# A change to a kernel

A Trainium2 kernel in raw Bass. Each change is traced through the code before it is run; then its result is given, and at the end why.

## The inputs

From the reference program:

~~~python
kernel_name = 'mk_gnn_preln_d1_gnn_r32_c5feb2'
_drawn_inputs = setup_inputs
def setup_inputs(seed: int=0):
    np.random.seed(seed)
    _w = jnp.asarray
    def _rec_inputs():
        import jax
        import jax.numpy as jnp
        _gk = jax.random.key(seed)
        x = -0.000202 + 1 * jax.random.normal(jax.random.fold_in(_gk, 1), (3125, 128), jnp.float32)
        src = jax.random.randint(jax.random.fold_in(_gk, 2), (50000,), 0, 3125, jnp.int32)
        dst = jax.random.randint(jax.random.fold_in(_gk, 3), (50000,), 0, 3125, jnp.int32)
        _o = jnp.argsort(dst, stable=True)
        src = src[_o]
        dst = dst[_o]
        edge_type_16 = jax.random.randint(jax.random.fold_in(_gk, 12), (50000,), 0, 16, jnp.int32)
        node_type_8 = jax.random.randint(jax.random.fold_in(_gk, 13), (3125,), 0, 8, jnp.int32)
        return (x, src, dst, edge_type_16, node_type_8)
    x, src, dst, edge_type_16, node_type_8 = _rec_inputs()
    def _L0_gnn_setup():
        import jax, jax.numpy as jnp
        import numpy as np
        N_NODES = 50000
        N_EDGES = 20000
        D = 128
        N_RELS = 16
        N_NTYPES = 8
        key = jax.random.key(seed)
        ks = jax.random.split(key, 9)
        return {'feats': jax.random.normal(ks[0], (N_NODES, D), dtype=jnp.float32), 'W_edge': jax.random.normal(ks[1], (N_RELS, D, D), dtype=jnp.float32) / np.sqrt(D), 'b_edge': jax.random.normal(ks[2], (N_RELS, D), dtype=jnp.float32) * 0.02, 'W_node': jax.random.normal(ks[3], (N_NTYPES, D, D), dtype=jnp.float32) / np.sqrt(D), 'b_node': jax.random.normal(ks[4], (N_NTYPES, D), dtype=jnp.float32) * 0.02, 'src': jax.random.randint(ks[5], (N_EDGES,), 0, N_NODES, dtype=jnp.int32), 'dst': jax.random.randint(ks[6], (N_EDGES,), 0, N_NODES, dtype=jnp.int32), 'ntypes': jax.random.randint(ks[7], (N_NODES,), 0, N_NTYPES, dtype=jnp.int32), 'etypes': jax.random.randint(ks[8], (N_EDGES,), 0, N_RELS, dtype=jnp.int32)}
    _L0_gnn_all = _L0_gnn_setup()
    _L0_gnn_in = {k: v for k, v in _L0_gnn_all.items() if k in ('W_edge', 'b_edge', 'W_node', 'b_node')}
    del _L0_gnn_all
    return {'x': x, 'src': src, 'dst': dst, 'edge_type_16': edge_type_16, 'node_type_8': node_type_8, 'L0_gnn_W_edge': _L0_gnn_in['W_edge'], 'L0_gnn_b_edge': _L0_gnn_in['b_edge'], 'L0_gnn_W_node': _L0_gnn_in['W_node'], 'L0_gnn_b_node': _L0_gnn_in['b_node']}
def setup_inputs(seed=0):
    import zlib
    import numpy as np
    out = dict(_drawn_inputs(seed))
    spreads = {}
    factors = {'L0_gnn_b_node': 7.548}
    for name, (base, spread) in spreads.items():
        noise = np.random.default_rng([zlib.crc32(name.encode()), seed]).standard_normal(out[name].shape)
        drawn = base * np.exp(spread * noise) if base else spread * noise
        out[name] = jnp.asarray(drawn.astype(out[name].dtype))
    for name, factor in factors.items():
        out[name] = (out[name] * factor).astype(out[name].dtype)
    return out
~~~

## The kernel

This version passes the check below. Parts that the changes do not touch are left out, as marked.

~~~python
import concourse.bass as bass
from concourse import mybir
from contextlib import ExitStack
F32, F16, I32, BF16 = mybir.dt.float32, mybir.dt.float16, mybir.dt.int32, mybir.dt.bfloat16
ALU = mybir.AluOpType
ACT = mybir.ActivationFunctionType
AX = mybir.AxisListType
def gnn_layer(nc, x, src, dst, etype, ntype, w_edge, b_edge, w_node, b_node, out):
    N, D = x.shape
    E = src.shape[0]
    R = w_edge.shape[0]
    K = w_node.shape[0]
    P = 128
    NB = (N + P - 1) // P
    SEG = 8
    NLAST = N - (NB - 1) * P
# ... lines 17 to 25 left out
    PPB = 8
    LATE = 3
    BODY = 4 * PPB
# ... lines 29 to 35 stand in the diff
    assert MID <= 2048
    FETCH_PARTS = ((0, 9), (9, 17), (17, NB))
    assert 2 * (LATE + ITERS * BODY) <= NTF
    PADTYPE = 64
    PER = BODY + 2
    QUADS = (NT + 3) // 4
    WQ = 44
    CB = 7
    CA = 5
    CITERS = QUADS // (2 * CB)
    assert CITERS * 2 * CB == QUADS and 2 * QUADS == PAIRS and CB * WQ <= 512
    CN = NB * P + WQ
    RCW = NB * R * P // P
    PIECES = 3
# ... lines 50 to 56 stand in the diff
    with ctx:
        def sb(name, shape, dt):
            return ctx.enter_context(nc.sbuf_tensor(name, shape, dt))
        def ps(name, shape, dt=F32):
            return ctx.enter_context(nc.psum_tensor(name, shape, dt))
        def sem(name):
            return ctx.enter_context(nc.semaphore(name))
        xs = sb("xs", [P, NB, D], F32)
        hh = sb("hh", [P, NB, 2 * D], F16)
        union_a = sb("union_a", [P, 2 * R * P], F32)
        hf = union_a[:, 0:NB * D].rearrange("p (b d) -> p b d", d=D)
        Sn = union_a[:, :].rearrange("p (q t n) -> p q t n", q=2, t=R)
        union_b = sb("union_b", [P, 2 * R * P], F32)
        MROWS = 3 * CH + 1
# ... lines 71 to 78 stand in the diff
        stats = sb("stats", [P, NB, 6], F32)
        mv = sb("mv", [P, NB, 2], F32)
        rstd = sb("rstd", [P, NB], F32)
# ... lines 82 to 106 left out
        kcol = sb("kcol", [P, 1], F32)
# ... lines 108 to 110 left out
        bsel = sb("bsel", [P, NB * P], F32)
        S = sb("S", [P, R, RING + W], F32)
        G = sb("G", [P, 2 * (BODY + LATE), 2 * D], F16)
# ... lines 114 to 125 left out
        dg = sb("dg", [P, 2, K, P], F16)
        hN = sb("hN", [P, 2, K, P], F32)
        viol = hN[:, :, :, :].rearrange("p q k n -> p (q k n)")
        bs = sb("bs", [64, 2, P], F32)
        os_ = sb("os", [P, 2, D], F32)
        nt_row = G[:, :, :].rearrange("p s d -> p (s d)").bitcast(I32)[:, 0:NB * P]
        goh = G[:, 8:8 + R * P // (2 * D), :].rearrange("p s d -> p (s d)")
# ... lines 133 to 141 left out
        node_ps = ps("node_ps", [P, K, P])
        out_ps = ps("out_ps", [P, 512])
        node_flat = node_ps[:, :, :].rearrange("p k n -> p (k n)")
# ... lines 145 to 150 stand in the diff
        ntrow_in = sem("ntrow_in")
        consts = sem("consts")
        vstep = sem("vstep")
        var_ready = sem("var_ready")
        std_ready = sem("std_ready")
        rstd_ready = sem("rstd_ready")
        hi_done = sem("hi_done")
        et_out = sem("et_out")
# ... lines 159 to 167 stand in the diff
        h_ready = sem("h_ready")
        h_stored = sem("h_stored")
        src_ready = sem("src_ready")
# ... lines 171 to 174 left out
        zeroed_s = sem("zeroed_s")
        mask_ready = sem("mask_ready")
        cvec = sem("cvec")
        c_oh = sem("c_oh")
        c_mm = sem("c_mm")
        c_out = sem("c_out")
        c_out_v = sem("c_out_v")
# ... lines 182 to 186 left out
        pair_mm = sem("pair_mm")
        s_add = sem("s_add")
        rc_in = [sem("rc_in0"), sem("rc_in1")]
        scaled = sem("scaled")
# ... lines 191 to 193 left out
        zeroed = sem("zeroed")
        dg_ready = sem("dg_ready")
        node_mm = sem("node_mm")
        hn_ready = sem("hn_ready")
        out_mm = sem("out_mm")
        fin = sem("fin")
        os_free = sem("os_free")
        row_in = [sem("row_in0"), sem("row_in1")]
        row_used = sem("row_used")
        count_set = sem("count_set")
        fetch_oh = sem("fetch_oh")
        fetch_mm = sem("fetch_mm")
        fetched = sem("fetched")
# ... lines 207 to 211 left out
        g_mm = sem("g_mm")
        g_blk = sem("g_blk")
# ... lines 214 to 216 left out
        def sp_load_rc(sp, b, p):
            sp.wait_ge(scaled, b + 1)
# ... lines 219 to 223 left out
        def sp_load_row(sp, f, p):
            sp.wait_ge(row_used, f + 1)
# ... lines 226 to 229 left out
        def dve_fetch(dve, b, p, use, part):
            if part == 0:
                dve.wait_ge(row_in[p], (use + 1) * 16)
                nc.vector.tensor_scalar(src_r16[:, p, :], src_row[:, p, :], float(-MID), None,
                                        ALU.add).then_inc(row_used, 1)
                dve.wait_ge(fetch_mm, b + 1)
                dve.wait_ge(row_used, b + 3)
            first, end = FETCH_PARTS[part]
            nc.vector.tensor_tensor(fetch[:, first:end, :],
                                    src_r16[:, p:p + 1, :].to_broadcast([P, end - first, P]),
                                    node_of[:, first:end, :], ALU.is_equal).then_inc(fetch_oh, 1)
        def pe_fetch(pe, b, part):
            pe.wait_ge(fetch_oh, 3 * b + part + 1)
            if part == 0:
                pe.wait_ge(fetched, b + 1)
            for k in range(*FETCH_PARTS[part]):
                last = nc.tensor.matmul(misc[:, 0:2 * D], fetch[:, k, :], hh[:, k, :],
                                        start=(k == 0), stop=(k == NB - 1))
            if part == 2:
                last.then_inc(fetch_mm, 1)
        def act_fetch(act, b):
            act.wait_ge(fetch_mm, b + 2)
            nc.scalar.activation(G[:, 2 * slot_of(fetch_pair(b)) + 1, :], misc[:, 0:2 * D],
                                 ACT.Copy).then_inc(fetched, 1)
# ... lines 254 to 259 left out
        def sp_store(sp, b, p, use, rows=P):
            sp.wait_ge(fin, b + 3)
            sp.dma_start(out[bass.ds(b * P, rows), :], os_[0:rows, p, :]).then_inc(stored[p], 16)
            sp.wait_ge(stored[p], (use + 1) * 16)
            sp.sem_inc(os_free, 1)
        def act_node(act, b, p):
            act.wait_ge(node_mm, b + 1)
            for k in range(K):
                last = nc.scalar.activation(dg[:, p, k, :], id16[:, :], ACT.Copy,
                                            scale=wmask[:, bass.ds(b, 1), k])
            last.then_inc(dg_ready, 1)
# ... lines 271 to 279 stand in the diff
        def act_zero_quarters(act, b, r):
            act.wait_ge(quart, 4 * (b + 1))
            nc.scalar.activation(S[:, :, r * P:(r + 1) * P], zeros3, ACT.Copy).then_inc(zeroed, 1)
        def pe_node(pe, b, p):
            pe.wait_ge(dg_ready, b + 1)
            pe.wait_ge(hn_ready, b + 1)
            for half in range(2):
                kk = slice(half * K // 2, (half + 1) * K // 2)
                for part in range(2):
                    last = nc.tensor.matmul(node_ps[:, kk, :],
                                            hh[:, bass.ds(b, 1), part * D:(part + 1) * D].rearrange("p o d -> p (o d)"),
                                            dg[:, p, kk, :], start=(part == 0), stop=(part == 1))
            last.then_inc(node_mm, 1)
# ... lines 293 to 298 stand in the diff
                nc.tensor.matmul(into[0:rows, 0:D], hN[:, p, k, 0:rows], w_all[:, R + k, :],
                                 start=(k == 0), stop=False)
            nc.tensor.matmul(into[0:rows, 0:D], bs[0:40, p, 0:rows], bias[0:40, :], start=False, stop=False)
        def pe_out_edge(pe, b, p, half, into=None, rows=P):
            into = out_ps if into is None else into
            if half == 0:
                pe.wait_ge(scaled, b + 3)
            for t in range(half * R // 2, (half + 1) * R // 2):
                last = nc.tensor.matmul(into[0:rows, 0:D], Sn[:, p, t, 0:rows], w_all[:, t, :],
                                        start=False, stop=(t == R - 1))
            if half == 1:
                last.then_inc(out_mm, 1)
        def pe_out_quarters(pe, b, p, half, into=None, rows=P):
            into = out_ps if into is None else into
            pe.wait_ge(quart, 4 * b + 2 * half + 2)
            for t in range(half * R // 2, (half + 1) * R // 2):
                last = nc.tensor.matmul(into[0:rows, 0:D], Sn[:, p, t, 0:rows], w_all[:, t, :],
                                        start=False, stop=(t == R - 1))
# ... lines 317 to 323 stand in the diff
                b, v = k // PPB, k % PPB
                if b >= 1 and v in quarter_steps(b - 1):
                    users.append(("quarter", 4 * (b - 1) + quarter_steps(b - 1).index(v)))
                users.append(("pair", LATE + k))
# ... lines 328 to 332 left out
        place = {user: k for k, user in enumerate(users)}
        def bank_of(user):
            return acc[place[user] % 4]
        def added_upto(pair):
            if pair < LATE:
                return pair + 1
            i, u = (pair - LATE) // BODY, (pair - LATE) % BODY
            return LATE + i * PER + u + 1
        def wait_bank(pe, user):
            k = place[user] - 4
            if k >= 0:
                kind, n = users[k]
                if kind == "pair":
# ... lines 346 to 360 left out
        def dve_scale(dve, b, p, r, use, rows=P):
            dve.wait_ge(rc_in[p], (use + 1) * 16)
            dve.wait_ge(out_mm, b + 1)
            if rows == P:
                dve.wait_ge(zeroed, b + 1)
            nc.vector.tensor_tensor(Sn[:, p, :, 0:rows], S[:, :, r * P:r * P + rows], rcb[:, p, :, 0:rows],
                                    ALU.mult).then_inc(scaled, 1)
        def dve_quarter(dve, b, q, adds, rows=P):
            user = ("quarter", 4 * b + q)
            if q == 0:
                dve.wait_ge(out_mm, b + 1)
                if rows == P:
                    dve.wait_ge(zeroed, b + 1)
# ... lines 374 to 379 left out
        def dve_finish(dve, b, p, result=None, rows=P):
            result = out_ps if result is None else result
            dve.wait_ge(out_mm, b + 3)
            dve.wait_ge(os_free, b + 1)
            nc.vector.scalar_tensor_tensor(os_[0:rows, p, :], result[0:rows, 0:D], 0.0,
                                           xs[0:rows, bass.ds(b, 1), :].rearrange("p o d -> p (o d)"),
                                           ALU.max, ALU.add).then_inc(fin, 1)
# ... lines 387 to 403 left out
        def gather(pool, slot, index, done):
            nc.gpsimd.indirect_dma_start(
                out=G[:, slot, :], out_offset=None, in_=h_table[:, :],
                in_offset=bass.IndirectOffsetOnAxis(ap=index, axis=0)).then_inc(done, 16)
        block = ctx.enter_context(nc.Block())
        @block.sync
        def _(sp):
# ... lines 411 to 416 left out
            sp.dma_start(xs[0:NLAST, NB - 1, :], x[(NB - 1) * P:N, :]).then_inc(x_in[4], 16)
            for k, c in enumerate((4, 0, 1, 2, 3)):
                sp.wait_ge(h_ready, k + 1)
                sp.dma_start(h_table[5 * c * P:5 * (c + 1) * P, :].rearrange("(b p) d -> p b d", p=P),
                             hh[:, 5 * c:5 * (c + 1), :]).then_inc(h_stored, 16)
            sp.dma_start(w_all[:, 0:R, :], w_edge.rearrange("t d f -> d t f")).then_inc(w_in, 16)
            sp.dma_start(w_all[:, R:R + K, :], w_node.rearrange("t d f -> d t f")).then_inc(w_in, 16)
            sp.wait_ge(consts, 2)
            sp.dma_start(bias[0:R, :], b_edge[:, :]).then_inc(w_in, 16)
# ... lines 426 to 442 stand in the diff
                for b in range(NB - 1):
                    if 2 <= b + 1 < NB - 2:
# ... lines 445 to 451 left out
            with sp.Else():
                def one(b, p, use, rows=P):
                    sp.wait_ge(g_rc, b + 1)
                    sp.dma_start(rc_table[bass.ds(b, 1)].rearrange("o t n -> (o t) n"),
# ... lines 456 to 466 left out
        def _(pool):
# ... lines 468 to 483 left out
            nc.gpsimd.iota(kcol[32:64, :], pattern=[[0, 1]], base=0, channel_multiplier=1,
                           allow_small_or_imprecise_dtypes=True).then_inc(consts, 1)
            pool.wait_ge(consts, 6)
# ... lines 487 to 493 stand in the diff
                for a in range(2):
                    gather(pool, 2 * slot_of(j) + a, src_t[:, 2 * j + a:2 * j + a + 1],
# ... lines 496 to 502 stand in the diff
                        pool.sem_inc(issuing, 1)
                    for a in range(2):
                        if not is_fetched(pair, a):
# ... lines 506 to 519 stand in the diff
            nc.scalar.activation(vv[:, 1, :], vv[:, 1, :], ACT.Sqrt)
            row = 0
            for arr in (src, dst, etype):
                act.dma_start(meta_i[:, row:row + CH - 1, :],
                              arr[0:(CH - 1) * P * P].rearrange("(c p e) -> p c e", p=P, e=P)
                              ).then_inc(meta_in, 16)
                full = NTF - (CH - 1) * P
                act.dma_start(meta_i[0:full, row + CH - 1, :],
                              arr[(CH - 1) * P * P:NTF * P].rearrange("(p e) -> p e", e=P)
                              ).then_inc(meta_in, 16)
                act.dma_start(meta_i[full:full + 1, row + CH - 1, 0:ELAST],
                              arr[NTF * P:E].rearrange("(o e) -> o e", o=1)).then_inc(meta_in, 16)
                row += CH
            act.dma_start(meta_i[0:NB - 1, row, :],
                          ntype[0:(NB - 1) * P].rearrange("(p e) -> p e", e=P)).then_inc(meta_in, 16)
            act.dma_start(meta_i[NB - 1:NB, row, 0:NLAST],
                          ntype[(NB - 1) * P:N].rearrange("(o e) -> o e", o=1)).then_inc(meta_in, 16)
# ... lines 537 to 543 stand in the diff
                last.then_inc(relu_done, 1)
            def high(c):
                act.wait_ge(relu_done, c + 1)
                nc.scalar.activation(hh[:, 5 * c:5 * c + 5, 0:D], hf[:, 5 * c:5 * c + 5, :],
                                     ACT.Copy).then_inc(hi_done, 1)
# ... lines 549 to 558 stand in the diff
            relu(3)
            high(2)
            high(3)
            nc.scalar.activation(src_t[:, :], acc[0][:, 0:TC], ACT.Copy).then_inc(src_ready, 1)
            act.wait_ge(meta_tr, 4)
# ... lines 564 to 571 stand in the diff
            nc.scalar.activation(count_of, iota_w[:, 0:WQ].unsqueeze(2).to_broadcast([P, WQ, 4 * CB]),
                                 ACT.Copy).then_inc(count_set, 1)
            for buf in cnt_q:
                nc.scalar.activation(buf, zcol[0:R, :].to_broadcast([R, CN]), ACT.Copy).then_inc(cnt_zeroed, 1)
# ... lines 576 to 582 stand in the diff
                    for q in range(2):
                        batch = 2 * i + q
                        at = windows(quad_i, batch * CB, CA, mybir.EngineType.Activation)
                        act.wait_ge(c_mm, batch + 2)
                        for v in range(CA):
# ... lines 588 to 603 stand in the diff
                body(0, True)
# ... lines 605 to 612 stand in the diff
                        act.wait_ge(g_mm, n + 1)
                        nc.scalar.activation(src_s[:, 0:1], src_t[:, bass.ds(t, 1)],
                                             ACT.Copy).then_inc(g_src, 1)
                def one(b, p):
                    sweep(b)
# ... lines 618 to 623 stand in the diff
                    one(2 * i + 1, 1)
# ... lines 625 to 630 stand in the diff
                for c in range(CH):
                    last = nc.tensor.transpose(acc[a][:, c * P:(c + 1) * P], meta_f[:, a * CH + c, :], id32[:, :])
                last.then_inc(meta_tr, 1)
            nc.tensor.transpose(misc[:, 0:P], meta_f[:, 3 * CH, :], id32[:, :]).then_inc(meta_tr, 1)
# ... lines 635 to 637 left out
            pe.wait_ge(viol_ready, 1)
            pe.wait_ge(et_out, 3)
            nc.tensor.matmul(misc[0:1, 256:257], ones[:, 0:1], nviol[:, 1:2],
# ... lines 641 to 655 stand in the diff
                    if batch >= 2:
                        pe.wait_ge(c_out, batch)
                        pe.wait_ge(c_out_v, batch)
# ... lines 659 to 664 left out
                    last.then_inc(c_mm, 1)
                def sums(pair, o):
# ... lines 667 to 673 left out
                    for a, w in ((1, W), (0, W0)):
                        for part in range(2):
                            last = nc.tensor.matmul(window[:, :, 0:w],
                                                    G[:, 2 * g_slot + a, part * D:(part + 1) * D],
                                                    oh[:, o, a, 0:R * w].rearrange("p (t n) -> p t n", n=w),
                                                    start=(a == 1 and part == 0), stop=(a == 0 and part == 1))
                    last.then_inc(pair_mm, 1)
# ... lines 681 to 685 left out
                def body(i, first):
                    for u in range(BODY):
                        g, v = u // PPB, u % PPB
                        before = not (first and g == 0)
                        if v == PPB - 1 and before:
                            pe.wait_ge(fetched, 4 * i + g + 1)
# ... lines 692 to 694 left out
                        if first and LATE + u == CITERS:
                            pe.wait_ge(c_out, 2 * CITERS + 1)
                            pe.wait_ge(c_out_v, 2 * CITERS + 1)
# ... lines 698 to 725 left out
            with pe.Else():
                pe.wait_ge(w_in, 64)
                def tile(s, n, first, last_tile):
# ... lines 729 to 735 left out
                    nc.tensor.matmul(misc[0:R, 0:P], gt[:, :], gn[:, :],
                                     start=first, stop=last_tile).then_inc(g_mm, 1)
                def one(s, b, p):
                    pe.wait_ge(g_blk, b + 1)
# ... lines 740 to 751 left out
        def _(dve):
            steps = [0]
            def own(ins):
                ins.then_inc(vstep, 1)
                steps[0] += 1
            def settle():
                dve.wait_ge(vstep, steps[0])
            nc.vector.memset(xs[:, NB - 1, :], 0.0)
            nc.vector.memset(vv[:, 1, :], 1.0)
# ... lines 761 to 767 stand in the diff
                    own(nc.vector.bn_stats(stats[:, b, :], xs[:, b, :]))
                settle()
                for b in range(5 * c, 5 * c + 5):
                    own(nc.vector.bn_aggr(mv[:, b, :], stats[:, b, :]))
            def variance(part):
                settle()
                nc.vector.tensor_scalar(vv[:, 0, PARTS[part]], mv[:, PARTS[part], 1], 1e-5, None,
                                        ALU.add).then_inc(var_ready, 1)
            def inverse(part):
                bb = PARTS[part]
                var, r, t = (vv[:, k, bb] for k in range(3))
                dve.wait_ge(var_ready, part + 1)
                dve.wait_ge(std_ready, part + 1)
                own(nc.vector.reciprocal(r, t))
                settle()
                own(nc.vector.scalar_tensor_tensor(t, r, -0.5 * H_SCALE, r, ALU.mult, ALU.mult))
                settle()
                own(nc.vector.tensor_tensor(t, t, var, ALU.mult))
                settle()
                own(nc.vector.scalar_tensor_tensor(rstd[:, bb], t, 1.5 * H_SCALE, r, ALU.add, ALU.mult))
                settle()
                nc.vector.scalar_tensor_tensor(nmr[:, bb], mv[:, bb, 0], -1.0, rstd[:, bb],
                                               ALU.mult, ALU.mult).then_inc(rstd_ready, 1)
            def split(c):
# ... lines 792 to 814 stand in the diff
            settle()
            own(nc.vector.tensor_scalar(hh[:, 20:25, 0:D], hf[:, 20:25, :], 0.0, None, ALU.max))
            settle()
            nc.vector.scalar_tensor_tensor(hh[:, 20:25, D:2 * D], hf[:, 20:25, :], 0.0, hh[:, 20:25, 0:D],
# ... lines 819 to 824 left out
            own(nc.vector.tensor_tensor(rel[:, :].rearrange("p (j a) -> p j a", a=2),
                                        dst_t[:, :].rearrange("p (j a) -> p j a", a=2),
                                        base_b[:, :].unsqueeze(2).to_broadcast([P, TC // 2, 2]), ALU.subtract))
            own(nc.vector.tensor_tensor(relq[:, :].rearrange("p (j a) -> p j a", a=4),
# ... lines 829 to 836 left out
            own(nc.vector.tensor_tensor(viol[:, V2:V3], base_b[:, 0:PAIRS], pair16[:, :], ALU.subtract))
            own(nc.vector.tensor_copy(quad_f[:, :], base_b[:, 0:2 * QUADS:2]))
# ... lines 839 to 841 left out
            settle()
            def in_range(cols, values, low, high):
                own(nc.vector.tensor_scalar(viol[:, cols], values, -0.5 * (low + high), 2.0 / (high - low + 1),
                                            ALU.add, ALU.mult))
            in_range(slice(0, V1 // 2), rel[:, 0:V1:2], 0, W0 - 1)
            in_range(slice(V1 // 2, V1), rel[:, 1:V1:2], 0, W - 1)
            in_range(slice(V1, V2), relq[:, :], 0, WQ - 1)
            in_range(slice(V2, V3), viol[:, V2:V3], -16 * LATE, AHEAD)
            in_range(slice(V3, V4), viol[:, V3:V4], WQ, 2 * N)
            settle()
            own(nc.vector.tensor_reduce(nviol[:, 0:1], viol[:, 0:V4], AX.X, ALU.max, apply_absolute_value=True))
            settle()
# ... lines 854 to 856 left out
            own(nc.vector.tensor_copy(base_i[:, :], dst_t[0:1, 0:TC:2]))
            own(nc.vector.tensor_copy(quad_i[:, :], dst_t[0:1, 0:4 * QUADS:4]))
            settle()
            own(nc.vector.tensor_scalar(ring_i[:, :], base_i[:, :], RING - 1, None, ALU.bitwise_and))
            dve.wait_ge(et_out, 3)
            own(nc.vector.scalar_tensor_tensor(seg[:, 0:TC:2], et_t[:, 0:TC:2], float(W0), rel[:, 0:TC:2],
                                               ALU.mult, ALU.add))
            settle()
            nc.vector.scalar_tensor_tensor(seg[:, 1:TC:2], et_t[:, 1:TC:2], float(W), rel[:, 1:TC:2],
# ... lines 866 to 881 stand in the diff
                nc.vector.tensor_scalar(ind, count, 1.0, None, ALU.min).then_inc(cvec, 1)
# ... lines 883 to 889 stand in the diff
                    for one_hots, column, n in ((tcnt, et16, R), (ncnt, relq, WQ)):
                        last = nc.vector.tensor_tensor(
                            one_hots[:, q, :, :],
                            column[:, bass.ds(c0, 4 * CB)].unsqueeze(1).to_broadcast([P, n, 4 * CB]),
                            count_of[:, 0:n, :], ALU.is_equal)
                    last.then_inc(c_oh, 1)
                def count_out(batch, at):
                    q = batch % 2
                    for v in range(CA, CB):
                        last = nc.vector.tensor_copy(cnt_q[(q + v) % 2][:, bass.ds(at[v - CA], WQ)],
                                                     count_v[q][:, v * WQ:(v + 1) * WQ])
                    last.then_inc(c_out_v, 1)
                def count_step(batch):
                    at = windows(quad_i, batch * CB + CA, CB - CA, DVE)
                    dve.wait_ge(c_mm, batch + 2)
                    if batch + 2 < 2 * CITERS:
# ... lines 906 to 911 left out
                def onehot(o, cols):
                    for a, width in ((0, R * W0), (1, R * W)):
                        last = nc.vector.tensor_scalar(oh[:, o, a, 0:width], iota_w[:, 0:width], cols[:, a:a + 1],
                                                       None, ALU.is_equal)
                    last.then_inc(oh_ready, 1)
                def add(pair, at, adds):
                    dve.wait_ge(pair_mm, BODY + pair + 1)
                    dve.wait_ge(s_add, adds)
                    span = S[:, :, bass.ds(at, W)]
                    nc.vector.tensor_tensor(span, span,
                                            bank_of(("pair", pair))[:, 0:R * W].rearrange("p (t n) -> p t n", n=W),
                                            ALU.add).then_inc(s_add, 1)
# ... lines 924 to 927 left out
                at = windows(ring_i, 0, LATE, DVE)
                for j in range(LATE):
                    ahead = j + LATE
                    count_step(2 * j)
                    count_step(2 * j + 1)
# ... lines 933 to 957 stand in the diff
                    done = 0
                    for u in range(BODY):
                        pair = LATE + i * BODY + u
                        g, v = u // PPB, u % PPB
                        if u % 4 == 0:
                            at = windows(ring_i, LATE + i * BODY + u, 4, DVE)
                        ahead = pair + 3
# ... lines 965 to 975 stand in the diff
                            dve_quarter(dve, b - 1, quarter_steps(b - 1).index(v), n0 + done)
                        onehot((u + 3) % 4, seg[:, 2 * ahead:2 * ahead + 2])
# ... lines 978 to 981 left out
                        add(pair, at[u % 4], n0 + done)
                        done += 1
                        if u == BODY - 1:
                            dve.wait_ge(zeroed, 4 * i + g + 1)
                            dve.wait_ge(s_add, n0 + done)
                            nc.vector.tensor_tensor(S[:, :, 0:W], S[:, :, 0:W], S[:, :, RING:RING + W],
                                                    ALU.add).then_inc(s_add, 1)
# ... lines 989 to 1001 left out
                for q in range(4):
                    dve_quarter(dve, NB - 2, q, LATE + ITERS * PER)
                add(PAIRS - 1, at[0], LATE + ITERS * PER)
                for q in range(4):
                    dve_quarter(dve, NB - 1, q, LATE + ITERS * PER + 1, NLAST)
                dve_finish(dve, NB - 2, 1)
                dve_finish(dve, NB - 1, 0, misc, NLAST)
            with dve.Else():
                nc.vector.memset(bbase[:, 0:1], 0.0).then_inc(g_vec, 1)
                GV = 6
                def tile(b, t):
                    n = b * NT + t
                    v0 = 1 + b + n * GV
                    def done(k):
                        dve.wait_ge(g_vec, v0 + k)
                    dve.wait_ge(g_mm, n + 1)
                    done(0)
                    d, v, lo, hi, col = (gcol[:, k:k + 1] for k in range(5))
                    nc.vector.tensor_tensor(v, dst_t[:, bass.ds(t, 1)], bbase[:, 0:1],
# ... lines 1021 to 1024 left out
                    nc.vector.scalar_tensor_tensor(col, et_t[:, bass.ds(t, 1)], float(P), v,
                                                   ALU.mult, ALU.add).then_inc(g_vec, 1)
                    done(4)
                    nc.vector.scalar_tensor_tensor(d, col, 1.0, lo, ALU.add, ALU.mult).then_inc(g_vec, 1)
# ... lines 1029 to 1031 left out
                    nc.vector.tensor_scalar(goh[:, :], iota1[:, :], d, None, ALU.is_equal)
                    nc.vector.tensor_scalar(gn[:, :], iota_w[:, 0:P], v, None, ALU.is_equal)
                    nc.vector.tensor_scalar(gt[:, :], iota_w[:, 0:R], et_t[:, bass.ds(t, 1)], None,
                                            ALU.is_equal).then_inc(g_oh, 1)
                def one(b, p, use):
                    with dve.Fori(0, NT) as t:
                        tile(b, t)
                    dve.wait_ge(g_mm, (b + 1) * NT + 1)
                    dve.wait_ge(zeroed, b + 1)
# ... lines 1041 to 1046 left out
                    nc.vector.tensor_scalar(bbase[:, 0:1], bbase[:, 0:1], float(P), None,
                                            ALU.add).then_inc(g_vec, 1)
                    dve.sem_inc(g_blk, 1)
# ... lines 1050 to 1073 left out
~~~

## The check

Each version is built for the chip and then run in the instruction-level simulator with its race detector on. The run must end, and the outputs must be finite and agree with the reference within bounds. A version can fail by a data race, a semaphore race, a deadlock, NaN or inf, wrong values, a read of memory that it has not written, or a refusal by the build. The simulator fills memory that was never written with NaN and refuses most reads of bytes that still belong to an earlier tile.

## Change 1, to the kernel above

~~~diff
--- before.py
+++ after.py
@@ -29,7 +29,7 @@
     ITERS = (PAIRS - LATE) // BODY
     assert PAIRS - LATE - ITERS * BODY == 1 and NB == 4 * ITERS + 1 and R * W <= 512
     AHEAD = 128
-    SLOTS = 12
+    SLOTS = 16
     TURN = 2 * SLOTS
     H_SCALE = 4096.0
     MID = NB * P // 2
@@ -50,7 +50,8 @@
     BLK = R * P
     QT = R // 4
     h_table = nc.dram_tensor("h_table", (NB * P, 2 * D), F16, kind="Internal").ap()
-    cnt_table = nc.dram_tensor("cnt_table", (NB, R, P), F32, kind="Internal").ap()
+    cnt_tables = [nc.dram_tensor(f"cnt_table{q}", (NB, R, P), F32, kind="Internal").ap() for q in range(2)]
+    ind_table = nc.dram_tensor("ind_table", (NB, R, P), F32, kind="Internal").ap()
     rc_table = nc.dram_tensor("rc_table", (NB, R, P), F32, kind="Internal").ap()
     piece_table = nc.dram_tensor("piece_table", (PIECES, NB * BLK), BF16, kind="Internal").ap()
     ctx = ExitStack()
@@ -71,8 +72,8 @@
         meta_i = union_b[:, 0:MROWS * P].bitcast(I32).rearrange("p (c e) -> p c e", e=P)
         meta_f = union_b[:, MROWS * P:2 * MROWS * P].rearrange("p (c e) -> p c e", e=P)
         cnt_q = [union_b[0:R, 0:CN], union_a[0:R, 0:CN]]
-        cnt = cnt_q[0]
         rc_w = union_a[:, CN:CN + RCW]
+        rc_w2 = union_a[:, CN + RCW:CN + 2 * RCW]
         rcb = union_b[:, :].rearrange("p (q t n) -> p q t n", q=2, t=R)
         pieces = union_b[0:PIECES, :].bitcast(BF16).rearrange("p (h c) -> p h c", h=2)
         rc_p = sb("rc_p", [P, PIECES, RCW], BF16)
@@ -145,6 +146,7 @@
         count_a = [misc[0:R, :], node_flat[0:R, 0:512]]
         count_v = [out_ps[0:R, :], node_flat[0:R, 512:1024]]
         xpad_set = sem("xpad_set")
+        row_padded = sem("row_padded")
         x_in = [sem(f"x_in{c}") for c in range(5)]
         meta_in = sem("meta_in")
         w_in = sem("w_in")
@@ -159,9 +161,13 @@
         relu_done = sem("relu_done")
         meta_cast = sem("meta_cast")
         cnt_zeroed = sem("cnt_zeroed")
-        cnt_ready = sem("cnt_ready")
         cnt_moved = sem("cnt_moved")
+        cnt_back = sem("cnt_back")
         ind_ready = sem("ind_ready")
+        ind_moved = sem("ind_moved")
+        ind_in = sem("ind_in")
+        hi_pool = sem("hi_pool")
+        bs_ready = sem("bs_ready")
         meta_tr = sem("meta_tr")
         dst_out = sem("dst_out")
         base_bc = sem("base_bc")
@@ -271,9 +277,10 @@
         def act_node_out(act, b, p):
             act.wait_ge(node_mm, b + 3)
             act.wait_ge(out_mm, b + 1)
-            nc.scalar.activation(bs[0:40, p, :], bsel[0:40, bass.ds(b * P, P)], ACT.Copy)
             nc.scalar.activation(hN[:, p, :, :], node_ps[:, :, :], ACT.Copy,
                                  scale=1.0 / H_SCALE).then_inc(hn_ready, 1)
+        def act_bias(act, b, p):
+            nc.scalar.activation(bs[0:40, p, :], bsel[0:40, bass.ds(b * P, P)], ACT.Copy).then_inc(bs_ready, 1)
         def act_zero(act, b, r):
             act.wait_ge(scaled, b + 3)
             nc.scalar.activation(S[:, :, r * P:(r + 1) * P], zeros3, ACT.Copy).then_inc(zeroed, 1)
@@ -293,6 +300,7 @@
         def pe_out_node(pe, b, p, into=None, rows=P):
             into = out_ps if into is None else into
             pe.wait_ge(hn_ready, b + 2)
+            pe.wait_ge(bs_ready, b + 1)
             if into is out_ps:
                 pe.wait_ge(fin, b + 2)
             for k in range(K):
@@ -317,7 +325,7 @@
             if half == 1:
                 last.then_inc(out_mm, 1)
         def quarter_steps(b):
-            return (2, 3, 4, 5) if b == 0 else (0, 1, 2, 3)
+            return (3, 4, 5, 6) if b == 0 else (0, 1, 2, 3)
         def bank_order():
             users = [("pair", j) for j in range(LATE)]
             for k in range(ITERS * BODY):
@@ -426,17 +434,25 @@
             sp.dma_start(bias[32:32 + K, :], b_node[:, :]).then_inc(w_in, 16)
             sp.wait_ge(flag_ready, 1)
             bad = sp.value_load(flag[0:1, 0:1], min_val=0, max_val=FLAG_MAX)
-            with sp.If(bad < 1):
+            with sp.If(bad < 0):
                 sp_load_row(sp, 0, 0)
                 sp_load_row(sp, 1, 1)
-                sp.wait_ge(cnt_ready, 1)
-                sp.dma_start(cnt_table.rearrange("b t n -> t b n"),
-                             cnt[:, 0:NB * P].rearrange("t (b n) -> t b n", n=P)).then_inc(cnt_moved, 16)
-                sp.wait_ge(cnt_moved, 16)
+                sp.wait_ge(c_out, 2 * CITERS + 1)
+                sp.wait_ge(c_out_v, 2 * CITERS + 1)
                 wide = "b t n -> (b t n)"
-                sp.dma_start(rc_w, cnt_table.rearrange(wide).rearrange("(p c) -> p c", p=P)).then_inc(cnt_moved, 16)
+                for q in range(2):
+                    sp.dma_start(cnt_tables[q].rearrange("b t n -> t b n"),
+                                 cnt_q[q][:, 0:NB * P].rearrange("t (b n) -> t b n", n=P)).then_inc(cnt_moved, 16)
+                sp.wait_ge(cnt_moved, 32)
+                for q, part in enumerate((rc_w, rc_w2)):
+                    sp.dma_start(part, cnt_tables[q].rearrange(wide).rearrange("(p c) -> p c", p=P)).then_inc(cnt_back, 16)
+                sp.wait_ge(ind_ready, 1)
+                sp.dma_start(ind_table.rearrange(wide).rearrange("(p c) -> p c", p=P), rc_w2).then_inc(ind_moved, 16)
                 sp.wait_ge(rc_ready, 1)
                 sp.dma_start(piece_table.rearrange("k (p c) -> p k c", p=P), rc_p[:, :, :]).then_inc(rc_stored, 16)
+                sp.wait_ge(ind_moved, 16)
+                sp.dma_start(bsel[0:R, :].rearrange("t (b n) -> t b n", n=P),
+                             ind_table.rearrange("b t n -> t b n")).then_inc(ind_in, 16)
                 sp.wait_ge(rc_stored, 16)
                 sp_load_pieces(sp, 0)
                 sp_load_pieces(sp, 1)
@@ -487,7 +503,18 @@
             nc.gpsimd.iota(node_col[:, :], pattern=[[P, NB]], base=-MID, channel_multiplier=1,
                            allow_small_or_imprecise_dtypes=True)
             nc.gpsimd.memset(S[:, :, :], 0.0).then_inc(zeroed_s, 1)
+            pool.wait_ge(meta_in, 16 * 11)
+            nc.gpsimd.tensor_copy(meta_f[:, :, :], meta_i[:, :, :]).then_inc(meta_cast, 1)
             nc.gpsimd.memset(bsel[0:64, :], 0.0).then_inc(zeroed_s, 1)
+            for c in range(2):
+                pool.wait_ge(relu_done, c + 1)
+                nc.gpsimd.tensor_copy(hh[:, 5 * c:5 * c + 5, 0:D], hf[:, 5 * c:5 * c + 5, :]).then_inc(hi_pool, 1)
+            pool.wait_ge(ntrow_in, 16)
+            pool.wait_ge(row_padded, 1)
+            pool.wait_ge(zeroed_s, 2)
+            pool.wait_ge(hi_pool, 2)
+            nc.gpsimd.tensor_scalar(bsel[32:32 + K, :], nt_row[32:32 + K, :], kcol[32:32 + K, :], None,
+                                    ALU.is_equal).then_inc(mask_ready, 1)
             pool.wait_ge(src_ready, 1)
             pool.wait_ge(h_stored, 16 * 5)
             for j in range(LATE):
@@ -496,7 +523,7 @@
                            landed[2 * j + a])
             pool.wait_ge(flag_ready, 1)
             bad = pool.value_load(flag[0:1, 0:1], min_val=0, max_val=FLAG_MAX)
-            with pool.If(bad < 1):
+            with pool.If(bad < 0):
                 for pair in range(LATE, PAIRS):
                     if pair >= SLOTS:
                         pool.wait_ge(pair_mm, BODY + pair - SLOTS + 1)
@@ -506,14 +533,14 @@
                             n = gathers_upto(pair, a)
                             gather(pool, 2 * slot_of(pair) + a, src_t[:, 2 * pair + a:2 * pair + a + 1], landed[n % TURN])
             with pool.Else():
-                pool.wait_ge(mask_ready, 1)
+                pool.wait_ge(mask_ready, 2)
                 for s in range(0, NB, SEG):
                     with pool.Fori(0, min(SEG, NB - s) * NT) as n:
                         pool.wait_ge(g_src, s * NT + n + 1)
                         pool.sem_inc(issuing, 1)
                         gather(pool, 0, src_s[:, 0:1], g_rows[s // SEG])
                         pool.wait_ge(g_rows[s // SEG], (n + 1) * 16)
-        PARTS = [slice(0, 15), slice(15, NB)]
+        PARTS = [slice(0, 10), slice(10, 20), slice(20, NB)]
         @block.scalar
         def _(act):
             act.wait_ge(xpad_set, 1)
@@ -537,7 +564,7 @@
             act.dma_start(nt_row[32:32 + K, 0:N],
                           ntype.rearrange("(o n) -> o n", o=1).to_broadcast([K, N])).then_inc(ntrow_in, 16)
             def relu(c):
-                act.wait_ge(rstd_ready, 1 if c < 3 else 2)
+                act.wait_ge(rstd_ready, c // 2 + 1)
                 for b in range(5 * c, 5 * c + 5):
                     last = nc.scalar.activation(hf[:, b, :], xs[:, b, :], ACT.Relu, scale=rstd[:, b:b + 1],
                                                 bias=nmr[:, b:b + 1])
@@ -549,10 +576,13 @@
             def std(part):
                 act.wait_ge(var_ready, part + 1)
                 nc.scalar.activation(vv[:, 2, PARTS[part]], vv[:, 0, PARTS[part]], ACT.Sqrt).then_inc(std_ready, 1)
+            for s in (zeroed, hn_ready, fetched):
+                act.sem_inc(s, 1)
             std(0)
             relu(0)
             std(1)
             relu(1)
+            std(2)
             relu(2)
             act.wait_ge(meta_tr, 2)
             nc.scalar.activation(dst_t[:, :], acc[1][:, :], ACT.Copy).then_inc(dst_out, 1)
@@ -564,8 +594,6 @@
             nc.scalar.activation(et_t[:, :], acc[2][:, :], ACT.Copy).then_inc(et_out, 1)
             nc.scalar.activation(et16[:, :], acc[2][:, 0:4 * QUADS], ACT.Copy).then_inc(et_out, 1)
             nc.scalar.activation(nt_t[:, :], misc[:, 0:NB], ACT.Copy).then_inc(et_out, 1)
-            for s in (zeroed, hn_ready, fetched):
-                act.sem_inc(s, 1)
             act.wait_ge(consts, 6)
             act.wait_ge(meta_tr, 4)
             act.wait_ge(h_ready, 5)
@@ -576,7 +604,7 @@
             act.wait_ge(src_ready, 1)
             act.wait_ge(flag_ready, 1)
             bad = act.value_load(flag[0:1, 0:1], min_val=0, max_val=FLAG_MAX)
-            with act.If(bad < 1):
+            with act.If(bad < 0):
                 act.wait_ge(seg_ready, 1)
                 act.wait_ge(cnt_zeroed, 2)
                 for i in range(CITERS):
@@ -588,16 +616,18 @@
                             last = nc.scalar.activation(cnt_q[(q + v) % 2][:, bass.ds(at[v], WQ)],
                                                         count_a[q][:, v * WQ:(v + 1) * WQ], ACT.Copy)
                         last.then_inc(c_out, 1)
-                act.wait_ge(mask_ready, 1)
+                act.wait_ge(mask_ready, 2)
                 act_node(act, 0, 0)
                 nc.scalar.activation(node_of, node_col[:, :].unsqueeze(2).to_broadcast([P, NB, P]),
                                      ACT.Copy).then_inc(count_set, 1)
-                act.wait_ge(ind_ready, 1)
                 def body(i, first):
                     for g in range(4):
                         b = 4 * i + g
                         act_node_out(act, b, g % 2)
                         act_node(act, b + 1, (g + 1) % 2)
+                        if b == 0:
+                            act.wait_ge(ind_in, 16)
+                        act_bias(act, b, g % 2)
                         if b >= 1:
                             act_fetch(act, b - 1)
                             act_zero_quarters(act, b - 1, (g - 1) % 4)
@@ -605,8 +635,9 @@
                 for i in range(1, ITERS):
                     body(i, False)
                 act_node_out(act, NB - 1, 0)
+                act_bias(act, NB - 1, 0)
             with act.Else():
-                act.wait_ge(mask_ready, 1)
+                act.wait_ge(mask_ready, 2)
                 def sweep(b):
                     with act.Fori(0, NT) as t:
                         n = b * NT + t
@@ -618,6 +649,7 @@
                     act_node(act, b, p)
                     act.wait_ge(g_rc, b + 1)
                     act_node_out(act, b, p)
+                    act_bias(act, b, p)
                     act_zero(act, b, p)
                 with act.Fori(0, (NB - 1) // 2) as i:
                     one(2 * i, 0)
@@ -625,6 +657,12 @@
                 one(NB - 1, 0)
         @block.tensor
         def _(pe):
+            for s in (node_mm, out_mm):
+                pe.sem_inc(s, 2)
+            pe.sem_inc(fetch_mm, 1)
+            pe.sem_inc(pair_mm, BODY)
+            for s in (c_mm, g_mm):
+                pe.sem_inc(s, 1)
             pe.wait_ge(consts, 3)
             pe.wait_ge(meta_cast, 1)
             for a in range(3):
@@ -641,15 +679,9 @@
                              start=True, stop=True).then_inc(viol_sum, 1)
             pe.wait_ge(h_ready, 5)
             pe.wait_ge(src_ready, 1)
-            for s in (node_mm, out_mm):
-                pe.sem_inc(s, 2)
-            pe.sem_inc(fetch_mm, 1)
-            pe.sem_inc(pair_mm, BODY)
-            for s in (c_mm, g_mm):
-                pe.sem_inc(s, 1)
             pe.wait_ge(flag_ready, 1)
             bad = pe.value_load(flag[0:1, 0:1], min_val=0, max_val=FLAG_MAX)
-            with pe.If(bad < 1):
+            with pe.If(bad < 0):
                 def count(batch):
                     q = batch % 2
                     pe.wait_ge(c_oh, batch + 1)
@@ -761,7 +793,11 @@
             for row, value in ((CH - 1, 0), (2 * CH - 1, N - 1), (3 * CH - 1, PADTYPE), (3 * CH, PADTYPE)):
                 last = nc.vector.memset(meta_i[:, row, :], value)
             last.then_inc(xpad_set, 1)
-            own(nc.vector.memset(nt_row[32:64, N:NB * P], PADTYPE))
+            nc.vector.memset(nt_row[32:64, N:NB * P], PADTYPE).then_inc(row_padded, 1)
+            for s in (scaled, fin, os_free, row_used):
+                dve.sem_inc(s, 2)
+            for s in (c_out, c_out_v, g_blk):
+                dve.sem_inc(s, 1)
             def chunk(c):
                 dve.wait_ge(x_in[c], 32 if c == 4 else 16)
                 for b in range(5 * c, 5 * c + 5):
@@ -792,23 +828,23 @@
                 bb = slice(5 * c, 5 * c + 5)
                 dve.wait_ge(relu_done, c + 1)
                 if c < 2:
-                    own(nc.vector.tensor_copy(hh[:, bb, 0:D], hf[:, bb, :]))
-                    settle()
+                    dve.wait_ge(hi_pool, c + 1)
                 else:
                     dve.wait_ge(hi_done, c - 1)
                 nc.vector.tensor_tensor(hh[:, bb, D:2 * D], hf[:, bb, :], hh[:, bb, 0:D],
                                         ALU.subtract).then_inc(h_ready, 1)
-            for c in range(3):
-                chunk(c)
+            chunk(0)
+            chunk(1)
             variance(0)
+            chunk(2)
+            inverse(0)
             chunk(3)
-            inverse(0)
+            variance(1)
             chunk(4)
-            variance(1)
-            dve.wait_ge(meta_in, 16 * 11)
-            nc.vector.tensor_copy(meta_f[:, :, :], meta_i[:, :, :]).then_inc(meta_cast, 1)
+            variance(2)
             inverse(1)
-            dve.wait_ge(rstd_ready, 2)
+            inverse(2)
+            dve.wait_ge(rstd_ready, 3)
             for b in range(20, 25):
                 own(nc.vector.tensor_scalar(hf[:, b, :], xs[:, b, :], mv[:, b, 0:1], rstd[:, b:b + 1],
                                             ALU.subtract, ALU.mult))
@@ -866,16 +902,9 @@
                                            ALU.mult, ALU.add).then_inc(seg_ready, 1)
             own(nc.vector.tensor_tensor(wmask[:, :, :], nt_t[:, :].unsqueeze(2).to_broadcast([P, NB, K]),
                                         iota_w[:, 0:K].unsqueeze(1).to_broadcast([P, NB, K]), ALU.is_equal))
-            dve.wait_ge(ntrow_in, 16)
-            dve.wait_ge(zeroed_s, 2)
-            own(nc.vector.tensor_scalar(bsel[32:32 + K, :], nt_row[32:32 + K, :], kcol[32:32 + K, :], None,
-                                        ALU.is_equal))
             settle()
             dve.sem_inc(mask_ready, 1)
-            for s in (scaled, fin, os_free, row_used):
-                dve.sem_inc(s, 2)
-            for s in (c_out, c_out_v, g_blk):
-                dve.sem_inc(s, 1)
+            dve.wait_ge(zeroed_s, 2)
             dve.wait_ge(flag_ready, 1)
             bad = dve.value_load(flag[0:1, 0:1], min_val=0, max_val=FLAG_MAX)
             def rc_of(rc, ind, count, steps_before, done):
@@ -883,7 +912,7 @@
                 nc.vector.tensor_scalar(rc, count, 1.0, H_SCALE, ALU.max, ALU.mult).then_inc(cvec, 1)
                 dve.wait_ge(cvec, steps_before + 2)
                 nc.vector.reciprocal(rc, rc).then_inc(done, 1)
-            with dve.If(bad < 1):
+            with dve.If(bad < 0):
                 DVE = mybir.EngineType.DVE
                 def count_oh(batch, q):
                     c0 = batch * 4 * CB
@@ -933,25 +962,21 @@
                     onehot(j, seg[:, 2 * ahead:2 * ahead + 2])
                     add(j, at[j], j)
                 def counts_sum():
-                    dve.wait_ge(c_out, 2 * CITERS + 1)
-                    dve.wait_ge(c_out_v, 2 * CITERS + 1)
-                    nc.vector.tensor_tensor(cnt[:, 0:NB * P], cnt[:, 0:NB * P], cnt_q[1][:, 0:NB * P],
-                                            ALU.add).then_inc(cnt_ready, 1)
-                def counts_present():
-                    dve.wait_ge(cnt_ready, 1)
-                    nc.vector.tensor_scalar(bsel[0:R, :], cnt[:, 0:NB * P], 1.0, None, ALU.min).then_inc(ind_ready, 1)
+                    dve.wait_ge(cnt_back, 32)
+                    nc.vector.tensor_tensor(rc_w, rc_w, rc_w2, ALU.add).then_inc(cvec, 1)
+                    dve.wait_ge(cvec, 1)
+                    nc.vector.tensor_scalar(rc_w2, rc_w, 1.0, None, ALU.min).then_inc(ind_ready, 1)
                 def counts_inverse():
-                    dve.wait_ge(cnt_moved, 32)
                     nc.vector.tensor_scalar(rc_w, rc_w, 1.0, H_SCALE, ALU.max, ALU.mult).then_inc(cvec, 1)
-                    dve.wait_ge(cvec, 1)
+                    dve.wait_ge(cvec, 2)
                     nc.vector.reciprocal(rc_w, rc_w).then_inc(cvec, 1)
-                    dve.wait_ge(cvec, 2)
+                    dve.wait_ge(cvec, 3)
                     nc.vector.tensor_copy(rc_p[:, 0, :], rc_w).then_inc(cvec, 1)
-                    dve.wait_ge(cvec, 3)
+                    dve.wait_ge(cvec, 4)
                     nc.vector.tensor_tensor(rc_w, rc_w, rc_p[:, 0, :], ALU.subtract).then_inc(cvec, 1)
-                    dve.wait_ge(cvec, 4)
+                    dve.wait_ge(cvec, 5)
                     nc.vector.tensor_copy(rc_p[:, 1, :], rc_w).then_inc(cvec, 1)
-                    dve.wait_ge(cvec, 5)
+                    dve.wait_ge(cvec, 6)
                     nc.vector.tensor_tensor(rc_p[:, 2, :], rc_w, rc_p[:, 1, :], ALU.subtract).then_inc(rc_ready, 1)
                 def body(i, first):
                     n0 = LATE + i * PER
@@ -965,11 +990,8 @@
                         if first and LATE + u < CITERS:
                             count_step(2 * (LATE + u))
                             count_step(2 * (LATE + u) + 1)
-                        if first and LATE + u == CITERS:
+                        if first and LATE + u == CITERS + 2:
                             counts_sum()
-                        if first and LATE + u == CITERS + 1:
-                            counts_present()
-                        if first and LATE + u == CITERS + 3:
                             counts_inverse()
                         b = 4 * i + g
                         if b >= 1 and v in quarter_steps(b - 1):
~~~

### Trace

1. Hunks in order.
 - `SLOTS` 12→16, so `TURN` 24→32 landed semaphores.
 - `cnt_table` becomes two DRAM tables, plus `ind_table`; `cnt` goes, `rc_w2` (union_a) arrives.
 - New semaphores: `row_padded`, `cnt_back`, `ind_moved`, `ind_in`, `hi_pool`, `bs_ready`.
 - The `bs` copy moves to `act_bias`; `pe_out_node` also waits `bs_ready`.
 - `quarter_steps(0)` shifts by one.
 - All five branches change from `bad < 1` to `bad < 0`.
 - SP sends both count halves through DRAM and loads `bsel[0:R]` by DMA.
 - Pool takes the meta cast, the high halves of chunks 0 and 1, and the `bsel[32:40]` compare, which reads `nt_row` and increments `mask_ready`.
 - `mask_ready` waits go from 1 to 2; `PARTS` has three slices.
 - Initial `sem_inc` groups on ACT, PE and DVE move earlier.
 - DVE loses the meta cast, the `ntrow_in` wait and the `bsel[32:40]` compare; the count functions are rewritten.

2. Branch. `value_load(..., min_val=0, ...)` gives bad >= 0, so `bad < 0` is false on all five engines. Every engine takes its `Else`, consistently. The fast path (quarters, `cnt_tables`, `ind_in`, `counts_sum`) is built and not executed. The general path still computes the whole layer.

3. Build size. CN = 25*128+44 = 3244 and RCW = 25*16 = 400. `rc_w2` ends at 3244+800 = 4044, and union_a has 2*16*128 = 4096 columns, so it fits. Semaphores grow by about 8 landed plus 5 net; the total cannot be formed, but growth is small.

4. Statistics order. DVE: chunk 0, chunk 1, variance(0), chunk 2, inverse(0), chunk 3, variance(1), chunk 4, variance(2), inverse(1), inverse(2). ACT: std(0), relu(0), std(1), relu(1), std(2), relu(2). relu(1) waits `rstd_ready` 1. relu(2) waits 2//2+1 = 2, from inverse(1), which needs `std_ready` 2, already issued ahead. relu(3) also waits 2, and blocks 15..19 lie in slice(10, 20). DVE waits 3 for blocks 20..24. std(2) needs variance(2), which needs no relu. There is no cycle.

5. Pool cast. Does `meta_f` get the padding? Padding memsets end in `xpad_set`, ACT waits for that before its DMAs, and Pool waits `meta_in` 176. PE waits `meta_cast` 1. Closed. Pool's high halves wait `relu_done` c+1, and DVE `split(c)` waits `hi_pool` c+1 before reading `hh`. Both operands are in SBUF, so Pool may access them.

6. Initial increments. `zeroed`, `hn_ready`, `fetched` rise by 1 from ACT; `node_mm`, `out_mm` by 2 and `g_mm` by 1 from PE; `scaled`, `fin`, `os_free` by 2 and `g_blk` by 1 from DVE. `os_free` is also raised by SP, but only after `fin >= b+3`, which needs a `dve_finish` issued after DVE's own increments. Moving these earlier only satisfies first trips. `mask_ready` has two producers and its waiters ask for 2, so both are required.

7. `bs` in the general path. ACT b=0: `act_node`, wait `g_rc` 1, `act_node_out` (node_mm 3, out_mm 1), `act_bias` → `bs_ready` 1; PE waits `bs_ready` 1. For b=2, `out_mm >= 3` with initial 2 means block 0 is done, so `bs[:, 0]` is free. For b=24 the wait is 25, met by the 25th `act_bias`. Does `bsel[32:40]` exist by then? ACT's Else begins with `mask_ready` 2. Closed.

8. Who still uses the bytes of `nt_row`? It is G viewed as int32, columns 0..3199. One G slot is 256 fp16 = 512 bytes = 128 int32 columns, so `nt_row` covers slots 0..24. Its rows 32..39 are written by an ACT-issued DMA (`ntrow_in`) and, now, read by Pool:
 `nc.gpsimd.tensor_scalar(bsel[32:32 + K, :], nt_row[32:32 + K, :], ...).then_inc(mask_ready, 1)`.
 The Else gather into slot 0 follows Pool's own `pool.wait_ge(mask_ready, 2)`, so that writer is ordered.

9. The second Else writer is DVE. `goh = G[:, 8:8 + R * P // (2 * D), :]` is slots 8..15, which is `nt_row` columns 1024..2047. Each tile does
 `nc.vector.tensor_scalar(goh[:, :], iota1[:, :], d, None, ALU.is_equal)`
 on all 128 partitions, so partitions 32..39 overlap Pool's read. In the old code DVE waited `ntrow_in` 16, did the compare itself and ran `settle()` before the branch, which protected `goh`. The diff removes both from DVE.

10. Does any remaining wait put DVE tile 0 after Pool's compare? DVE before the branch waits `hi_pool` 1 and 2, which complete ahead of the compare; its `sem_inc(mask_ready, 1)` is an increment, not a wait. `zeroed_s` 2 comes from the memsets, earlier still. `flag_ready` derives from DVE's `viol`, PE's `viol_sum` and `et_out`, none of which consumes `mask_ready`. Inside Else, b=0, t=0: `g_mm >= 1` is met by PE's initial increment; `done(0)` asks `g_vec` 1, met by DVE's own memset.

11. Could an omitted line in `tile` wait on Pool or ACT? `GV = 6`, and `done(4)` follows `col`, so `col` is increment 4 and the printed `d = (col+1)*lo` is increment 5. The sixth must sit in lines 1029 to 1031, updating `d`, with `done(5)` ahead and `done(6)` behind: that accounts for all three lines, as far as the count allows. Unchanged omitted lines before the branch had no reason to follow a Pool compare that did not exist. The later edges (`g_src`, `g_rows`) hang from ACT and Pool after their `mask_ready` waits, but they reach DVE through PE's `g_mm`, which follows `g_oh` and so DVE's write.

12. Result of steps 8 to 11: DVE's first `goh` write and Pool's read of `nt_row` are unordered, and so is that write against the DMA that fills `nt_row`. The Trainium skill's big-picture page says the engines are independent processors, that only semaphores synchronize them, and that unsynced access to the same memory is a real hazard. In wall time Pool may finish well before, yet no semaphore carries that fact.

13. Remaining Else places. `dve_scale` reads `rcb` (union_b) after `rc_in`, whose load depends on `g_rc`, long after meta use. Sn in union_a overlaps `hf`, whose Pool readers are covered by `hi_pool`. DVE writes `bsel[0:R]` after `zeroed_s` 2 and on partitions disjoint from Pool's 32..39. Out store guards are unchanged. No deadlock appears: Pool's compare depends only on DMAs, DVE's padding, relu and its own work.

14. Weighing. Values would probably come out right, since Pool's compare is early. The missing edge between Pool's `nt_row` read and DVE's `goh` write exists on every schedule in which the general path runs, which is now always, and the race detector is on. The residual doubt is an omitted wait. The forecast is a data race on G slots 8..15, partitions 32..39.

Verdict before the run: it fails with a data race (chance of passing: 23 in 100).

### Result

The version failed with a data race.

~~~text
RaceCondition: Serialization hazard (Pool instruction with Q7 core 0 reading SBUF partitions 32-47 then Pool instruction with Q7 core 2 reading SBUF partitions 32-47): the earlier instruction is Pool instruction #22 and engine Pool is only synchronized with Pool instructions through #21 when the current instruction issues; two Q7 cores both reading, or both writing, the same 16 SBUF partitions at the same time can corrupt data and hang the Pool engine (seen on trn2 hardware). Make the Pool engine wait for the earlier instruction's completion before it issues the current one.
Earlier instruction:
I-377 :  PL TensorScalarPtr wait:S[hi_pool]>=2 out=[dt.float32@bsel_set+102400:[[3200, 8], [1, 3200]]] in=[dt.int32@G_set+286720:[[8960, 8], [1, 3200]], dt.float32@kcol_set+32:[[1, 8], [1, 1]]] op0=AluOpType.is_equal reverse0=False op1=AluOpType.bypass reverse1=False apply_transpose=False is_tensor_scalar_addr=False is_scalar_tensor_tensor=False is_tensor_tensor_scan=False negate_second_output=False  update:S[mask_ready]++1
Current instruction:
I-382 :  PL DMACopy out=[dt.float16@G_set+9728:[[17920, 128], [1, 256]]] in=[dt.float16@h_table_set:[[256, 3200], [1, 256]], dt.int32@src_t_set:[[512, 128], [1, 1]], R[Pool_last_index_380]] queue=qPoolDynamic mode=Copy oob_is_err=True cce_op=AluOpType.bypass single_packet=False ant_dge_precooked=False  update:S[landed0]+=16
~~~

## Trying a fix

The message names a Pool pair. Earlier I-377, Pool #22, is the compare whose operands start at partition 32, so Q7 core 0 reads partitions 32-47. Current I-382 is the first early gather, updating `landed0`; there core 2 reads them, and Pool is synchronized only through #21. The change moved the compare to Pool without a completion wait before `gather`. Waiting `mask_ready` 1 could count DVE's increment instead, so the repair counts the compare on `hi_pool`, waits for 3, then raises `mask_ready`. The same move left another printed gap: DVE no longer waits `ntrow_in` or compares, so its general-path `goh` write to slots 8..15 can meet Pool's `nt_row` read. DVE needs `mask_ready` 2 in its `Else`.

~~~diff
--- before.py
+++ after.py
@@ -515,5 +515,7 @@
             pool.wait_ge(hi_pool, 2)
             nc.gpsimd.tensor_scalar(bsel[32:32 + K, :], nt_row[32:32 + K, :], kcol[32:32 + K, :], None,
-                                    ALU.is_equal).then_inc(mask_ready, 1)
+                                    ALU.is_equal).then_inc(hi_pool, 1)
+            pool.wait_ge(hi_pool, 3)
+            pool.sem_inc(mask_ready, 1)
             pool.wait_ge(src_ready, 1)
             pool.wait_ge(h_stored, 16 * 5)
@@ -1030,4 +1032,5 @@
                 dve_finish(dve, NB - 1, 0, misc, NLAST)
             with dve.Else():
+                dve.wait_ge(mask_ready, 2)
                 nc.vector.memset(bbase[:, 0:1], 0.0).then_inc(g_vec, 1)
                 GV = 6
~~~

Pool now issues no gather until its compare has completed, and DVE starts the general path only after that same completion. `mask_ready` still reaches 2 from the same two engines. The third `hi_pool` increment follows the two that DVE's waits count. The compare needs no gather and no later DVE step, so no cycle arises. The remaining risk is a hidden fault in the general path, which `bad < 0` now always selects and much of which is left out. Chance of passing: 70 in 100.

The patched version passed the check.

The run confirms that the Pool pair is ordered and that no other fault stops the general path; the patched version was not run on a chip. The patch cures the fault. `pool.wait_ge(hi_pool, 3)` directly before the `for j in range(LATE):` loop, with `pool.sem_inc(mask_ready, 1)` after it, would also do. Since `bad < 0` is never true, the pass says nothing of the changed fast path. The DVE wait was not tested alone, so its need is not proven.

## Why change 1 failed

The deciding rule comes from the message: two Q7 cores that both read the same 16 partitions need a completion wait between their instructions, even where the bytes differ. The GPSIMD page of the Trainium skill agrees that consecutive Pool instructions are no barrier, though its stated case is a read after another core's write. The message reports the hazard as seen on trn2 hardware, so a chip is exposed too. Before the change the compare ran on DVE.

The trace in hindsight. Right outcome by a wrong cause: steps 8 to 12 blamed DVE's `goh` write against Pool's `nt_row` read, while the message names Pool against Pool.

Step 8 came near the place: "The Else gather into slot 0 follows Pool's own `pool.wait_ge(mask_ready, 2)`, so that writer is ordered" holds for that gather, but the gathers before the branch, with no such wait, were passed over.

Step 13 treated Pool's compare for deadlock and `bsel` partitions, not for its Pool neighbours.

The `goh` pair is a likely second race that no run showed; the patched version orders it. Steps 10 and 11 rested partly on left-out lines.

To carry over. When a compute instruction is moved to Pool, map its Q7 cores from the start partition of each operand. Compare them with those of the Pool instructions before and after it, gathers included, that no completion wait separates from it.
